# A change to a kernel

A Trainium2 kernel in Tile. Each change is traced through the code before it is run; then its result is given, and at the end why.

## The inputs

From the reference program:

~~~python
kernel_name = 'mk_gnn_resnorm_d2_gnn_r16_25a2c8'
~~~

The reference program's inputs, by name, type and shape:

~~~text
x: float32 [3125, 256]
src: int32 [103125]
dst: int32 [103125]
L0_gnn_Wq: float32 [256, 256]
L0_gnn_bq: float32 [256]
L0_gnn_Wk: float32 [256, 256]
L0_gnn_bk: float32 [256]
L0_gnn_Wv: float32 [256, 256]
L0_gnn_bv: float32 [256]
L0_gnn_Wp: float32 [256, 256]
L0_gnn_bp: float32 [256]
L0_gnn_ln_g: float32 [256]
L0_gnn_ln_b: float32 [256]
L0_gnn_W1: float32 [1024, 256]
L0_gnn_b1: float32 [1024]
L0_gnn_W2: float32 [256, 1024]
L0_gnn_b2: float32 [256]
L1_gnn_W_s: float32 [256, 256]
L1_gnn_W_t: float32 [256, 256]
L1_gnn_W_attn: float32 [1, 256]
L1_gnn_W_fc: float32 [256, 256]
L1_gnn_b_fc: float32 [256]
~~~

## The kernel

This version passes the check below. Parts that the changes do not touch are left out, as marked.

~~~python
import math
from contextlib import ExitStack
import concourse.bass as bass
import concourse.tile as tile
from concourse import mybir
from concourse.bass import ds
from concourse._compat import with_exitstack
F32 = mybir.dt.float32
F32R = mybir.dt.float32r
BF16 = mybir.dt.bfloat16
I32 = mybir.dt.int32
AF = mybir.ActivationFunctionType
OP = mybir.AluOpType
AX = mybir.AxisListType
PSUM = bass.MemoryType.PSUM
DRAM = bass.MemoryType.DRAM
EXP_LN = "natural_log_exp_and_others"
P = 128
NB = 125
H = 8
HD = 32
EPS = 1e-5
CLIP = 10.0
DEN_LO = 1e-25
DEN_HI = 1e30
EMAX = 75.0
def col(ap1d):
    return ap1d.rearrange("(p o) -> p o", o=1)
@with_exitstack
def tile_gnn(ctx: ExitStack, tc: tile.TileContext, x, src, dst,
# ... lines 31 to 33 left out
    N, C = x.shape
    E = src.shape[0]
    FF = W1.shape[0]
    NW = N // NB
    EB = E // NB
    SL = CAP * P
    NS = NW * CAP
    NHI = -(-N // P)
    H3 = 3 * NHI
    KC = C // P
    FC = FF // P
    TW = C + 2
    SW = 2 * C + 2
    QS = 1.0 / math.sqrt(HD)
    SCLIP = CLIP * math.sqrt(HD)
    assert NW * NB == N and EB * NB == E and KC == 2 and CAP % 2 == 0 and SL <= E
    const = ctx.enter_context(tc.tile_pool(name="const", bufs=1))
    dram = ctx.enter_context(tc.tile_pool(name="dram", bufs=1, space=DRAM))
    ctx.enter_context(tc.manual_schedule())
    kv_d = dram.tile([N, 2 * C], F32, name="kv_d")
    drow_d = dram.tile([NW, SL], BF16, name="drow_d")
    lrow_d = dram.tile([NW, SL], BF16, name="lrow_d")
    tab_d = dram.tile([N, SW], F32, name="tab_d")
    t_d = dram.tile([N, 2 * TW], F32, name="t_d")
    xe_d = dram.tile([NW, P, CAP, C], F32, name="xe_d")
    ident = const.tile([P, P], F32, name="ident")
    jp = const.tile([P, P], I32, name="jp")
    nc.gpsimd.iota(jp, pattern=[[1, P]], base=0, channel_multiplier=-1)
    nc.vector.tensor_scalar(ident, jp, 0.0, None, op0=OP.is_equal)
    iota_f = const.tile([P, P], F32, name="iota_f")
    nc.gpsimd.iota(iota_f, pattern=[[1, P]], base=0, channel_multiplier=0,
                   allow_small_or_imprecise_dtypes=True)
    iota_b = const.tile([P, P], BF16, name="iota_b")
    nc.vector.tensor_copy(iota_b, iota_f)
    iota_p = const.tile([P, 1], F32, name="iota_p")
    nc.gpsimd.iota(iota_p, pattern=[[0, 1]], base=0, channel_multiplier=1,
                   allow_small_or_imprecise_dtypes=True)
    wbase = const.tile([P, NW], F32, name="wbase")
    nc.gpsimd.iota(wbase, pattern=[[NB, NW]], base=0, channel_multiplier=0,
                   allow_small_or_imprecise_dtypes=True)
    ones_c = const.tile([P, 1], F32, name="ones_c")
    nc.vector.memset(ones_c, 1.0)
    ones_r = const.tile([1, P], F32, name="ones_r")
    nc.vector.memset(ones_r, 1.0)
    eps_c = const.tile([P, 1], F32, name="eps_c")
    nc.vector.memset(eps_c, EPS)
    c15 = const.tile([P, 1], F32, name="c15")
    nc.vector.memset(c15, 1.5)
    identb = const.tile([P, P], BF16, name="identb")
    nc.vector.tensor_copy(identb, ident)
    WkvT = const.tile([P, KC, 2 * C], F32, name="WkvT")
    WqT = const.tile([P, KC, C], F32, name="WqT")
    WpT = const.tile([P, KC, C], F32, name="WpT")
    W1T = const.tile([P, KC, FF], F32, name="W1T")
    W2T = const.tile([P, FC, C], F32, name="W2T")
    WsT = const.tile([P, KC, C], F32, name="WsT")
    WtT = const.tile([P, KC, TW], F32, name="WtT")
    WfcT = const.tile([P, KC, C], F32, name="WfcT")
    brow = const.tile([1, 4, C], F32, name="brow")
    b1p = const.tile([P, FC], F32, name="b1p")
    wat = const.tile([P, C], F32, name="wat")
    srcI = const.tile([P, NS], I32, name="srcI")
    rel = const.tile([P, NS], F32, name="rel")
    inw = const.tile([P, NS], F32, name="inw")
    flags = const.tile([1, 4], F32, name="flags")
    nc.vector.memset(flags, 0.0)
    def transpose_weight(wn, rows, dst_of, ps_pool, pool):
        R = rows // P
        cols = wn.shape[2]
        for k in range(cols // P):
            for r0 in range(0, R, 4):
                n = min(4, R - r0)
                ps = ps_pool.tile([P, 4, P], F32, name="wtp", bufs=2)
                for r in range(n):
                    nc.tensor.transpose(ps[:, r, :], wn[:, r0 + r, k * P:(k + 1) * P], ident)
                nc.scalar.activation(dst_of(k, r0 * P, n * P),
                                     ps[:, :n, :].rearrange("p r c -> p (r c)"), AF.Copy)
    with tc.tile_pool(name="su", bufs=2) as su, tc.tile_pool(name="sups", bufs=2, space=PSUM) as sups:
        def load_w(W, name):
            rows, cols = W.shape
            t = su.tile([P, rows // P, cols], F32, name=name, bufs=1)
            nc.sync.dma_start(t, W.rearrange("(r p) c -> p r c", p=P))
            return t
        dstI = su.tile([NB, EB], I32, name="dstI", bufs=1)
        nc.sync.dma_start(dstI, dst.rearrange("(p e) -> p e", p=NB))
        wk_n = load_w(Wk, "wk_n")
        wv_n = load_w(Wv, "wv_n")
        xin = su.tile([NB, NW, C], F32, name="xin", bufs=1)
        xv = x.rearrange("(w p) c -> p w c", p=NB)
        w0 = 0
        while w0 < NW:
            w1 = min(NW, w0 + 5)
            nc.sync.dma_start(xin[:, w0:w1, :], xv[:, w0:w1, :])
            w0 = w1
        bkv = su.tile([NB, 2, C], F32, name="bkv", bufs=1)
        nc.scalar.dma_start(bkv[:, 0, :], bk.partition_broadcast(NB))
        nc.scalar.dma_start(bkv[:, 1, :], bv.partition_broadcast(NB))
        for i, b in enumerate((bq, bp, b2, b_fc)):
            nc.scalar.dma_start(brow[:, i, :], b.rearrange("(o c) -> o c", o=1))
        nc.scalar.dma_start(wat, W_attn[0].partition_broadcast(P))
        transpose_weight(wk_n, C, lambda k, l, n: WkvT[:, k, l:l + n], sups, su)
        transpose_weight(wv_n, C, lambda k, l, n: WkvT[:, k, C + l:C + l + n], sups, su)
        dstF = su.tile([NB, EB], F32, name="dstF", bufs=1)
        nc.vector.tensor_copy(dstF, dstI)
        cnt = su.tile([NB, NW], F32, name="cnt", bufs=1)
        nc.vector.memset(cnt, 0.0)
        scr = su.tile([NB, EB], F32, name="scr", bufs=1)
        for w in range(1, NW):
            nc.vector.tensor_scalar(scr, dstF, float(NB * w), 0.0, op0=OP.is_lt, op1=OP.add,
                                    accum_out=cnt[:, w:w + 1])
        pso = sups.tile([1, NW], F32, name="misc", bufs=1)
        nc.tensor.matmul(pso, ones_c[:NB], cnt, start=True, stop=True)
        offI = su.tile([1, NW], I32, name="offI", bufs=1)
        nc.vector.tensor_scalar(offI, pso, float(E - SL), None, op0=OP.min)
        WG = 5
        for g0 in range(0, NW, WG):
            g1 = min(NW, g0 + WG)
            n = g1 - g0
            si = su.tile([CAP, WG, P], I32, name="si")
            di = su.tile([CAP, WG, P], I32, name="di")
# ... lines 154 to 157 left out
            sf = su.tile([CAP, WG, P], F32, name="sf")
            df = su.tile([CAP, WG, P], F32, name="df")
# ... lines 160 to 163 left out
            db = su.tile([CAP, WG, P], BF16, name="db")
            nc.vector.tensor_copy(db[:, :n], df[:, :n])
            nc.sync.dma_start(drow_d[g0:g1].rearrange("w (j p) -> j w p", p=P), db[:, :n])
            lI = su.tile([CAP, WG, P], I32, name="lI")
            nc.vector.tensor_scalar(lI[:, :n], si[:, :n], P - 1, None, op0=OP.bitwise_and)
            lb = su.tile([CAP, WG, P], BF16, name="lb")
            nc.vector.tensor_copy(lb[:, :n], lI[:, :n])
            nc.sync.dma_start(lrow_d[g0:g1].rearrange("w (j p) -> j w p", p=P), lb[:, :n])
            ps = sups.tile([P, 2, WG * CAP], F32, name="idxp", bufs=1)
# ... lines 173 to 178 left out
        for w in range(NW):
            if w % 2 == 0:
                m = min(2, NW - w)
                psx = sups.tile([P, 2, KC, NB], F32, name="psx")
                for i in range(m):
# ... lines 184 to 186 left out
                xT = su.tile([P, 2, KC, NB], F32, name="xT")
                nc.scalar.activation(xT[:, :m], psx[:, :m], AF.Copy)
            ps = sups.tile([NB, 2 * C], F32, name="pskv")
            for k in range(KC):
                nc.tensor.matmul(ps, xT[:, w % 2, k, :], WkvT[:, k, :], start=(k == 0), stop=(k == KC - 1))
            kvt = su.tile([NB, 2 * C], F32, name="kvt", bufs=3)
            nc.vector.tensor_tensor(kvt, ps, bkv.rearrange("p a c -> p (a c)"), op=OP.add)
            nc.scalar.dma_start(kv_p[:, w, :], kvt)
        nc.vector.tensor_scalar(inw, rel, 0.0, float(NB - 1), op0=OP.max, op1=OP.min)
        nc.vector.tensor_tensor(inw, inw, rel, op=OP.is_equal)
        cov = su.tile([P, 1], F32, name="cov", bufs=1)
        nc.vector.tensor_reduce(cov, inw, AX.X, OP.add)
        psc = sups.tile([1, 1], F32, name="misc", bufs=1)
        nc.tensor.matmul(psc, ones_c, cov, start=True, stop=True)
        nc.vector.tensor_scalar(flags[:, 0:1], psc, float(E), None, op0=OP.not_equal)
        wn = load_w(Wq, "wq_n")
        transpose_weight(wn, C, lambda k, l, n: WqT[:, k, l:l + n], sups, su)
        wn = load_w(Wp, "wp_n")
        transpose_weight(wn, C, lambda k, l, n: WpT[:, k, l:l + n], sups, su)
        wn = load_w(W1, "w1_n")
        transpose_weight(wn, FF, lambda k, l, n: W1T[:, k, l:l + n], sups, su)
        wn = su.tile([P, KC, FF], F32, name="w2_n", bufs=1)
# ... lines 209 to 214 left out
        wn = load_w(W_fc, "wf_n")
        transpose_weight(wn, C, lambda k, l, n: WfcT[:, k, l:l + n], sups, su)
        cols = su.tile([P, KC, 3], F32, name="cols", bufs=1)
        nc.scalar.dma_start(cols[:, :, 0], ln_g.rearrange("(k p) -> p k", p=P))
        nc.scalar.dma_start(cols[:, :, 1], ln_b.rearrange("(k p) -> p k", p=P))
        nc.scalar.dma_start(cols[:, :, 2], W_attn[0].rearrange("(k p) -> p k", p=P))
        b1c = su.tile([P, FC], F32, name="b1c", bufs=1)
        nc.scalar.dma_start(b1c, b1.rearrange("(f p) -> p f", p=P))
        psb = sups.tile([P, FC], F32, name="misc", bufs=1)
        for f in range(FC):
            for k in range(KC):
                nc.tensor.matmul(psb[:, f:f + 1], W1T[:, k, f * P:(f + 1) * P], cols[:, k, 1:2],
                                 start=(k == 0), stop=(k == KC - 1))
        nc.vector.tensor_tensor(b1p, psb, b1c, op=OP.add)
        for k in range(KC):
            nc.vector.tensor_scalar(W1T[:, k, :], W1T[:, k, :], cols[:, k, 0:1], None, op0=OP.mult)
        psu = sups.tile([P, KC], F32, name="misc", bufs=1)
        for k in range(KC):
# ... lines 233 to 235 left out
        nc.vector.memset(WtT[:, :, C:], 0.0)
        nc.vector.tensor_scalar(WtT[:, :, C], psu, 0.2, None, op0=OP.mult)
    def copy_act(o, i):
        nc.scalar.activation(o, i, AF.Copy)
    def layer_norm(pool, xin_, o):
        st = pool.tile([NB, 6], F32, name="lst")
        nc.vector.bn_stats(st, xin_)
        mv = pool.tile([NB, 2], F32, name="lmv")
        nc.vector.bn_aggr(mv, st)
        yield
        r = pool.tile([NB, 6], F32, name="lrr")
# ... lines 247 to 254 left out
        yield
        nc.vector.tensor_scalar(o, xin_, mv[:, 0:1], r[:, 5:6], op0=OP.subtract, op1=OP.mult)
        yield
    def transpose_rows(pool, pp, xin_, name):
        ps = pp.tile([P, KC, NB], F32, name="np", bufs=2)
        for k in range(KC):
            nc.tensor.transpose(ps[:, k, :], xin_[:, k * P:(k + 1) * P], ident[:NB, :NB])
        t = pool.tile([P, KC, NB], F32, name=name)
        copy_act(t, ps)
        return t
    def make_q(pool, pp, xw):
        xT = transpose_rows(pool, pp, xw, "qxT")
        yield None
        ps = pp.tile([NB, C], F32, name="np", bufs=2)
        for k in range(KC):
            nc.tensor.matmul(ps, xT[:, k, :], WqT[:, k, :], start=(k == 0), stop=False)
        nc.tensor.matmul(ps, ones_r[:, :NB], brow[:, 0, :], start=False, stop=True)
        q2 = pool.tile([NB, 2, C], F32, name="q2")
        nc.scalar.activation(q2[:, 0, :].bitcast(F32R), ps, AF.Copy)
        nc.vector.tensor_tensor(q2[:, 1, :].bitcast(F32R), ps, q2[:, 0, :], op=OP.subtract)
        yield q2
    def expand(ps, ohT, q2):
        nc.tensor.matmul(ps, ohT.bitcast(F32R), q2[:, 0, :].bitcast(F32R), start=True, stop=False)
        nc.tensor.matmul(ps, ohT.bitcast(F32R), q2[:, 1, :].bitcast(F32R), start=False, stop=True)
    def node_phase(pool, pp, acc, xw, tab_dst, t_dst):
        rd = pool.tile([NB, H], F32, name="rd")
        nc.vector.tensor_scalar(rd, acc[:, C:], 1e-6, None, op0=OP.max)
        nc.vector.reciprocal(rd, rd)
        wvn = pool.tile([NB, C], F32, name="wvn")
        nc.vector.tensor_tensor(wvn.rearrange("p (h d) -> p h d", h=H),
                                acc[:, :C].rearrange("p (h d) -> p h d", h=H),
                                rd[:, :, None].to_broadcast([NB, H, HD]), op=OP.mult)
        yield
        wT = transpose_rows(pool, pp, wvn, "nT")
        yield
        ps = pp.tile([NB, C], F32, name="np", bufs=2)
        for k in range(KC):
            nc.tensor.matmul(ps, wT[:, k, :], WpT[:, k, :], start=(k == 0), stop=False)
        nc.tensor.matmul(ps, ones_r[:, :NB], brow[:, 1, :], start=False, stop=True)
        xr = pool.tile([NB, C], F32, name="xr")
        nc.vector.tensor_tensor(xr, ps, xw, op=OP.add)
        yield
        xh = pool.tile([NB, C], F32, name="xh")
        yield from layer_norm(pool, xr, xh)
        nc.vector.tensor_tensor(xr, xr, xw, op=OP.add)
        hT = transpose_rows(pool, pp, xh, "nT")
        yield
        g = pool.tile([P, FC, NB], F32, name="gel")
        pss = []
        for f0 in range(0, FC, 4):
            ps = pp.tile([P, 4, P], F32, name="np", bufs=2)
# ... lines 306 to 313 left out
            nc.scalar.activation(g[:, f, :], pss[f // 4][:, f % 4, :NB], AF.Gelu, bias=b1p[:, f:f + 1])
        nc.scalar.preload_act_table_set(EXP_LN)
        yield
        ps = pp.tile([NB, C], F32, name="np", bufs=2)
        nc.tensor.matmul(ps, ones_r[:, :NB], brow[:, 2, :], start=True, stop=False)
        for f in range(FC):
            nc.tensor.matmul(ps, g[:, f, :], W2T[:, f, :], start=False, stop=(f == FC - 1))
            if f % 2:
                yield
        nc.vector.tensor_tensor(xr, ps, xr, op=OP.add)
        row = pool.tile([NB, SW], F32, name="row")
        yield from layer_norm(pool, xr, row[:, TW:])
        x1T = transpose_rows(pool, pp, row[:, TW:], "nT")
        yield
        pss = pp.tile([NB, C], F32, name="np", bufs=2)
# ... lines 329 to 331 left out
        pst = pp.tile([NB, TW], F32, name="np", bufs=2)
# ... lines 333 to 335 left out
        th = pool.tile([NB, 2, TW], F32, name="th")
        nc.scalar.activation(th[:, 0, :].bitcast(F32R), pst, AF.Copy)
        yield
        nc.vector.tensor_tensor(pss, pst[:, :C], row[:, :C], op=OP.add)
        nc.vector.tensor_tensor(th[:, 1, :].bitcast(F32R), pst, th[:, 0, :], op=OP.subtract)
        sl = pool.tile([NB, 1], F32, name="sl")
        nc.vector.scalar_tensor_tensor(wvn, pss, 0.0, wat[:NB], op0=OP.max, op1=OP.mult, accum_out=sl)
        nc.vector.scalar_tensor_tensor(row[:, C:C + 1], sl, -0.8, pst[:, C:C + 1],
                                       op0=OP.mult, op1=OP.subtract)
        nc.vector.memset(row[:, C + 1:C + 2], 0.0)
        nc.sync.dma_start(tab_dst, row)
        nc.sync.dma_start(t_dst, th.rearrange("p a c -> p (a c)"))
        yield
    def final_phase(pool, pp, agg, x1, out_dst):
        ag = pool.tile([NB, C], F32, name="ag")
        copy_act(ag, agg)
        yield
        aT = transpose_rows(pool, pp, ag, "aT")
        yield
        ps = pp.tile([NB, C], F32, name="np", bufs=2)
        for k in range(KC):
            nc.tensor.matmul(ps, aT[:, k, :], WfcT[:, k, :], start=(k == 0), stop=False)
        nc.tensor.matmul(ps, ones_r[:, :NB], brow[:, 3, :], start=False, stop=True)
        y = pool.tile([NB, C], F32, name="y")
        nc.vector.tensor_tensor(y, ps, x1, op=OP.add)
        o = pool.tile([NB, C], F32, name="o")
        yield from layer_norm(pool, y, o)
        nc.sync.dma_start(out_dst, o)
        yield
    def run_all(gen):
        r = None
        for v in gen:
            r = v
        return r
    def gather(o, table, idx):
        nc.gpsimd.indirect_dma_start(out=o, out_offset=None, in_=table,
                                     in_offset=bass.IndirectOffsetOnAxis(ap=idx, axis=0))
# ... lines 373 to 376 left out
    PR = CAP // 2
    class Background:
        def __init__(self):
            self.gens = []
        def add(self, gen):
            self.gens.append(gen)
            return gen
        def tick(self):
            if self.gens and next(self.gens[0], self) is self:
                self.gens.pop(0)
        def finish(self, gen):
            while gen in self.gens:
                self.tick()
        def drain(self):
            while self.gens:
                self.tick()
    GB = 4
    GROUPS = [(w, b, min(GB, CAP - b)) for w in range(NW) for b in range(0, CAP, GB)]
    GPW = -(-CAP // GB)
    def target_onehot(pool, w, o):
        rb = pool.tile([NB, SL], BF16, name="rb", bufs=1)
        nc.sync.dma_start(rb, drow_d[w].partition_broadcast(NB))
        yield
        nc.vector.tensor_scalar(o, rb, iota_p[:NB], None, op0=OP.is_equal)
        yield
    def fast_l0():
        with tc.tile_pool(name="l0", bufs=2) as pool, \
                tc.tile_pool(name="l0n", bufs=2) as npool, \
                tc.tile_pool(name="l0p", bufs=2, space=PSUM) as pp:
            Q, DT, XW, KVP, WVT, OT, OH, ACC, SC, ST = {}, {}, {}, {}, {}, {}, {}, {}, {}, {}
            NG = len(GROUPS)
            bg = Background()
            def prologue(w):
                XW[w] = npool.tile([NB, C], F32, name="xw", bufs=3)
                nc.sync.dma_start(XW[w], x_w[w])
                DT[w] = pool.tile([NB, SL], BF16, name="dt")
                yield from target_onehot(pool, w, DT[w])
                for v in make_q(npool, pp, XW[w]):
                    Q[w] = v
                    yield
            def issue_gather(i):
                w, b0, n = GROUPS[i]
                KVP[i] = pool.tile([P, GB, 2 * C], F32, name="kvp", bufs=4)
                for a in range(n):
                    c = w * CAP + b0 + a
                    gather(KVP[i][:, a, :], kv_d[:, :], srcI[:, c:c + 1])
            def onehot_t(i):
                w, b0, n = GROUPS[i]
                OT[i] = pool.tile([NB, GB * P], F32, name="ot", bufs=3)
                nc.scalar.activation(OT[i][:, :n * P].bitcast(F32R), DT[w][:, b0 * P:(b0 + n) * P], AF.Copy)
            def score_mm(i):
                w, b0, n = GROUPS[i]
                SC[i] = pp.tile([P, GB, C], F32, name="qe")
                for a in range(n):
                    expand(SC[i][:, a, :], OT[i][:, a * P:(a + 1) * P], Q[w])
            def onehot(i):
                w, b0, n = GROUPS[i]
                ps = pp.tile([P, GB, P], BF16, name="tp", bufs=1)
                for a in range(n):
                    nc.tensor.transpose(ps[:, a, :NB], DT[w][:, (b0 + a) * P:(b0 + a + 1) * P], identb[:NB, :NB])
                OH[i] = pool.tile([P, GB, P], F32, name="oh", bufs=4)
                copy_act(OH[i][:, :n, :NB], ps[:, :n, :NB])
            def products(i):
                n = GROUPS[i][2]
                ST[i] = pool.tile([P, GB, C], F32, name="pr")
                nc.vector.tensor_tensor(ST[i][:, :n], SC[i][:, :n], KVP[i][:, :n, :C], op=OP.mult)
            def head_sums(i):
                n = GROUPS[i][2]
                s = pool.tile([P, GB, H], F32, name="s", bufs=3)
                nc.vector.tensor_reduce(s[:, :n], ST[i][:, :n].rearrange("p a (h d) -> p a h d", h=H), AX.X, OP.add)
                ST[i] = s
            def exps(i):
                n = GROUPS[i][2]
                s = ST[i]
                nc.vector.tensor_scalar(s[:, :n], s[:, :n], SCLIP, -SCLIP, op0=OP.min, op1=OP.max)
                WVT[i] = pool.tile([P, GB, C + H], F32, name="wv", bufs=3)
                nc.scalar.activation(WVT[i][:, :n, C:], s[:, :n], AF.Exp, scale=QS)
            def weigh(i):
                n = GROUPS[i][2]
                wv = WVT[i]
                nc.vector.tensor_tensor(
                    wv[:, :n, :C].rearrange("p a (h d) -> p a h d", h=H),
                    KVP[i][:, :n, C:].rearrange("p a (h d) -> p a h d", h=H),
                    wv[:, :n, C:, None].to_broadcast([P, n, H, HD]), op=OP.mult)
            def segsum(i, lo, hi):
                w, b0, n = GROUPS[i]
                if b0 == 0 and lo == 0:
                    ACC[w] = pp.tile([NB, C + H], F32, name="acc", bufs=1)
                for a in range(lo, min(hi, n)):
                    nc.tensor.matmul(ACC[w], OH[i][:, a, :NB], WVT[i][:, a, :],
                                     start=(b0 + a == 0), stop=(b0 + a == CAP - 1))
                if lo < n <= hi and b0 + n == CAP:
                    g = node_phase(npool, pp, ACC[w], XW[w], tab_w[w], t_w[w])
                    next(g)
                    bg.add(g)
            nc.scalar.preload_act_table_set(EXP_LN)
            PRO = {0: bg.add(prologue(0))}
            bg.finish(PRO[0])
            AH = 3
            for i in range(min(AH, NG)):
                issue_gather(i)
            onehot_t(0)
            onehot_t(1)
            score_mm(0)
            onehot(0)
            for i in range(NG + 2):
                w, b0, n = GROUPS[min(i, NG - 1)]
                live = i < NG
                if live and b0 == 0 and w + 1 < NW:
                    PRO[w + 1] = bg.add(prologue(w + 1))
                if i + 2 < NG:
                    w2 = GROUPS[i + 2][0]
                    if w2 != w:
                        bg.finish(PRO[w2])
                    onehot_t(i + 2)
                if live:
                    products(i)
                if i >= 2:
                    segsum(i - 2, 0, 2)
                bg.tick()
                if live:
                    head_sums(i)
                if i >= 2:
                    segsum(i - 2, 2, GB)
                bg.tick()
                if 1 <= i <= NG:
                    weigh(i - 1)
                if i + AH < NG:
                    issue_gather(i + AH)
                if i + 1 < NG:
                    score_mm(i + 1)
                bg.tick()
                if live:
                    exps(i)
                if i + 1 < NG:
                    onehot(i + 1)
                bg.tick()
            bg.drain()
    wE = const.tile([P, NS], F32, name="wE")
    hib = const.tile([P, NHI * 0 + NS], BF16, name="hib")
    lof = const.tile([P, NS], F32, name="lof")
    rd3 = const.tile([P, 3, NHI], BF16, name="rd3")
    def split3(pool, o, v, tmp, shape):
        nc.vector.tensor_copy(o[0], v)
        nc.vector.tensor_tensor(tmp, v, o[0], op=OP.subtract)
        nc.vector.tensor_copy(o[1], tmp)
        nc.vector.tensor_tensor(tmp, tmp, o[1], op=OP.subtract)
        nc.vector.tensor_copy(o[2], tmp)
    def hi_onehot(pool, w):
        oh = pool.tile([P, CAP, NHI], BF16, name="ohh")
        nc.vector.tensor_tensor(oh, hib[:, w * CAP:(w + 1) * CAP, None].to_broadcast([P, CAP, NHI]),
                                iota_b[:, None, :NHI].to_broadcast([P, CAP, NHI]), op=OP.is_equal)
        return oh
    def fast_l1a():
        with tc.tile_pool(name="la", bufs=2) as pool, \
                tc.tile_pool(name="lap", bufs=2, space=PSUM) as pp, \
                tc.tile_pool(name="lad", bufs=1, space=PSUM) as pd:
            hI = pool.tile([P, NS], I32, name="hI", bufs=1)
# ... lines 535 to 538 left out
            den = pd.tile([P, H3], F32, name="den")
            NP_ = NW * PR
            SR, OT, TH, R, E2 = {}, {}, {}, {}, {}
            def prologue(w):
                TH[w] = pool.tile([NB, 2, TW], F32, name="th")
                nc.sync.dma_start(TH[w].rearrange("p a c -> p (a c)"), t_w[w])
                rb = pool.tile([NB, SL], BF16, name="rb", bufs=1)
                nc.sync.dma_start(rb, drow_d[w].partition_broadcast(NB))
                R[w] = pool.tile([P, CAP], F32, name="R")
                E2[w] = pool.tile([P, CAP], F32, name="E2")
                yield
                ot = pool.tile([NB, SL], F32, name="ot")
                OT[w] = ot
                n = 4
                st = SL // n
                for i in range(n):
                    nc.vector.tensor_scalar(ot[:, i * st:(i + 1) * st].bitcast(F32R),
                                            rb[:, i * st:(i + 1) * st], iota_p[:NB], None,
                                            op0=OP.is_equal)
                    yield
            def issue_gather(i):
                SR[i] = pool.tile([P, 2, SW], F32, name="sr", bufs=6)
                w, j = divmod(i, PR)
                for a in range(2):
                    b = w * CAP + 2 * j + a
                    gather(SR[i][:, a, :], tab_d[:, :], srcI[:, b:b + 1])
            def block(i):
# ... lines 566 to 568 left out
                ps = pp.tile([P, 2, 512], F32, name="z")
                for a in range(2):
                    b = 2 * j + a
                    oh = OT[w][:, b * P:(b + 1) * P].bitcast(F32R)
                    nc.tensor.matmul(ps[:, a, :TW], oh, TH[w][:, 0, :].bitcast(F32R), start=True, stop=False)
                    nc.tensor.matmul(ps[:, a, :TW], oh, TH[w][:, 1, :].bitcast(F32R), start=False, stop=False)
                    nc.tensor.matmul(ps[:, a, :TW], ident, sr[:, a, :TW], start=False, stop=True)
                for a in range(2):
                    junk = pool.tile([P, C], BF16, name="junk")
                    nc.vector.scalar_tensor_tensor(junk, ps[:, a, :C], 0.0, wat, op0=OP.max, op1=OP.mult,
                                                   accum_out=R[w][:, 2 * j + a:2 * j + a + 1])
                nc.scalar.activation(E2[w][:, 2 * j:2 * j + 2], ps[:, :, C], AF.Copy)
            def window_end(w):
                s = slice(w * CAP, (w + 1) * CAP)
                e = pool.tile([P, CAP], F32, name="e")
                nc.vector.scalar_tensor_tensor(e, R[w], 0.8, E2[w], op0=OP.mult, op1=OP.add)
                nc.vector.tensor_scalar(e, e, EMAX, None, op0=OP.min)
                ex = pool.tile([P, CAP], F32, name="ex")
                nc.scalar.activation(ex, e, AF.Exp)
                oh = hi_onehot(pool, w)
                yield
                nc.vector.tensor_tensor(wE[:, s], ex, inw[:, s], op=OP.mult)
                w3 = pool.tile([P, CAP, 3], BF16, name="w3")
                split3(pool, [w3[:, :, k] for k in range(3)], wE[:, s], ex, None)
                yield
                r3 = pool.tile([P, CAP, 3, NHI], BF16, name="r3")
                for k in range(3):
                    nc.vector.tensor_tensor(r3[:, :, k, :], oh, w3[:, :, k:k + 1].to_broadcast([P, CAP, NHI]),
                                            op=OP.mult)
                    yield
                for b in range(CAP):
                    lo = pool.tile([P, P], BF16, name="lo", bufs=3)
                    nc.vector.tensor_scalar(lo, iota_b, lof[:, w * CAP + b:w * CAP + b + 1], None,
                                            op0=OP.is_equal)
                    nc.tensor.matmul(den, lo, r3[:, b].rearrange("p a c -> p (a c)"),
                                     start=(w == 0 and b == 0), stop=(w == NW - 1 and b == CAP - 1))
                    if b % 2:
                        yield
            run_all(prologue(0))
            bg = []
            AH = 4
            for i in range(min(AH, NP_)):
                issue_gather(i)
            for i in range(NP_):
                w, j = divmod(i, PR)
                if j == 2 and w + 1 < NW:
                    bg.append(prologue(w + 1))
                if i + AH < NP_:
# ... lines 617 to 629 left out
            d1 = pool.tile([P, NHI], F32, name="d1", bufs=1)
            nc.vector.tensor_copy(d1, den[:, :NHI])
            nc.vector.tensor_tensor(d1, d1, den[:, NHI:2 * NHI], op=OP.add)
            nc.vector.tensor_tensor(d1, d1, den[:, 2 * NHI:], op=OP.add)
            nid = pool.tile([P, NHI], F32, name="nid", bufs=1)
            nc.gpsimd.iota(nid, pattern=[[P, NHI]], base=0, channel_multiplier=1,
                           allow_small_or_imprecise_dtypes=True)
            nc.vector.tensor_scalar(nid, nid, float(N), None, op0=OP.is_ge)
            nc.vector.tensor_tensor(d1, d1, nid, op=OP.add)
            ok = pool.tile([P, 2, NHI], F32, name="ok", bufs=1)
            nc.vector.tensor_scalar(ok[:, 0], d1, DEN_LO, None, op0=OP.is_ge)
            nc.vector.tensor_scalar(ok[:, 1], d1, DEN_HI, None, op0=OP.is_le)
            okc = pool.tile([P, 1], F32, name="okc", bufs=1)
            nc.vector.tensor_reduce(okc, ok.rearrange("p a c -> p (a c)"), AX.X, OP.add)
            pso = pd.tile([1, 1], F32, name="pso")
            nc.tensor.matmul(pso, ones_c, okc, start=True, stop=True)
            nc.vector.tensor_scalar(flags[:, 1:2], pso, float(2 * P * NHI), None, op0=OP.not_equal)
            nc.vector.tensor_scalar(d1, d1, DEN_LO, None, op0=OP.max)
            rdn = pool.tile([P, NHI], F32, name="rdn", bufs=1)
            nc.vector.reciprocal(rdn, d1)
            split3(pool, [rd3[:, k, :] for k in range(3)], rdn, d1, None)
    def fast_l1b():
        G = 6
        with tc.tile_pool(name="lb", bufs=2) as pool, \
                tc.tile_pool(name="lbp", bufs=2, space=PSUM) as pp:
            AL, X1 = {}, {}
            def prologue(w):
                X1[w] = pool.tile([NB, C], F32, name="x1", bufs=3)
                nc.sync.dma_start(X1[w], tab_w[w][:, TW:])
                rb = pool.tile([P, SL], BF16, name="rb")
                nc.sync.dma_start(rb, lrow_d[w].partition_broadcast(P))
                oh = hi_onehot(pool, w)
                yield
                ot = pool.tile([P, SL], BF16, name="ot")
                nc.vector.tensor_scalar(ot, rb, iota_p, None, op0=OP.is_equal)
                yield
                rE = pool.tile([P, CAP], F32, name="rE")
                for b0 in range(0, CAP, G):
                    n = min(G, CAP - b0)
                    ps = pp.tile([P, G, 3, NHI], F32, name="rp")
                    for b in range(n):
                        nc.tensor.matmul(ps[:, b].rearrange("p a c -> p (a c)"), ot[:, (b0 + b) * P:(b0 + b + 1) * P],
                                         rd3.rearrange("p a c -> p (a c)"), start=True, stop=True)
                    m = pool.tile([P, G, 3, NHI], F32, name="m")
                    nc.vector.tensor_tensor(m[:, :n], ps[:, :n],
                                            oh[:, b0:b0 + n, None, :].to_broadcast([P, n, 3, NHI]),
                                            op=OP.mult)
                    nc.vector.tensor_reduce(rE[:, b0:b0 + n], m[:, :n].rearrange("p b a c -> p b (a c)"), AX.X, OP.add)
                    yield
                AL[w] = pool.tile([P, CAP], F32, name="al")
                nc.vector.tensor_tensor(AL[w], rE, wE[:, w * CAP:(w + 1) * CAP], op=OP.mult)
                yield
            BL = 4
            bg = []
            run_all(prologue(0))
            for w in range(NW):
                if w + 1 < NW:
                    bg.append(prologue(w + 1))
                acc = pp.tile([NB, C], F32, name="acc")
                for b0 in range(0, CAP, BL):
                    n = min(BL, CAP - b0)
                    xe = pool.tile([P, BL, C], F32, name="xe", bufs=4)
                    nc.sync.dma_start(xe[:, :n, :], xe_d[w][:, b0:b0 + n, :])
                    for b in range(b0, b0 + n):
                        A = pool.tile([P, P], F32, name="A", bufs=4)
                        c = w * CAP + b
                        nc.vector.tensor_scalar(A[:, :NB], iota_f[:, :NB], rel[:, c:c + 1], AL[w][:, b:b + 1],
                                                op0=OP.is_equal, op1=OP.mult)
                        nc.tensor.matmul(acc, A[:, :NB], xe[:, b - b0, :], start=(b == 0), stop=(b == CAP - 1))
# ... lines 699 to 708 left out
    def general():
        e_d = dram.tile([E], F32, name="e_d")
        m_d = dram.tile([N, 2], F32, name="m_d")
        def advance(wb):
            nc.vector.tensor_scalar(wb, wb, float(NB), None, op0=OP.add)
        def edge_ids(pool, j):
            ids = pool.tile([NB, 2], I32, name="ids")
            nc.sync.dma_start(ids[:, 0:1], col(src[ds(j * NB, NB)]))
            nc.sync.dma_start(ids[:, 1:2], col(dst[ds(j * NB, NB)]))
            return ids
        def one_hot(pool, oh, ids, wb):
            rl = pool.tile([NB, 1], F32, name="rl")
            nc.vector.tensor_tensor(rl, ids, wb, op=OP.subtract)
            nc.vector.tensor_scalar(oh, iota_f[:NB, :NB], rl, None, op0=OP.is_equal)
            return rl
        with tc.tile_pool(name="g0", bufs=1) as pool, tc.tile_pool(name="g0p", bufs=1, space=PSUM) as pp:
            wb = pool.tile([NB, 1], F32, name="wb")
            nc.vector.memset(wb, 0.0)
            oh = pool.tile([P, NB], F32, name="oh")
            nc.vector.memset(oh, 0.0)
            with tc.For_i(0, NW, 1) as w:
                xw = pool.tile([NB, C], F32, name="xw")
                nc.sync.dma_start(xw, x[ds(w * NB, NB), :])
                q2 = run_all(make_q(pool, pp, xw))
                acc = pool.tile([NB, C + H], F32, name="acc")
                nc.vector.memset(acc, 0.0)
                with tc.For_i(0, EB, 1) as j:
                    ids = edge_ids(pool, j)
                    kvp = pool.tile([NB, 2 * C], F32, name="kvp")
                    gather(kvp, kv_d[:, :], ids[:, 0:1])
                    one_hot(pool, oh[:NB], ids[:, 1:2], wb)
                    pt = pp.tile([NB, P], F32, name="pt")
                    nc.tensor.transpose(pt, oh, ident)
                    ohT = pool.tile([NB, P], F32, name="ohT")
                    nc.scalar.activation(ohT.bitcast(F32R), pt, AF.Copy)
                    pq = pp.tile([P, C], F32, name="pq")
                    expand(pq, ohT, q2)
                    pr = pool.tile([NB, C], F32, name="pr")
                    nc.vector.tensor_tensor(pr, pq[:NB], kvp[:, :C], op=OP.mult)
                    s = pool.tile([NB, H], F32, name="s")
                    nc.vector.tensor_reduce(s, pr.rearrange("p (h d) -> p h d", h=H), AX.X, OP.add)
                    nc.vector.tensor_scalar(s, s, SCLIP, -SCLIP, op0=OP.min, op1=OP.max)
                    wv = pool.tile([NB, C + H], F32, name="wv")
# ... lines 752 to 755 left out
                    pa = pp.tile([NB, C + H], F32, name="pa")
# ... lines 757 to 760 left out
        with tc.tile_pool(name="g1", bufs=1) as pool, tc.tile_pool(name="g1p", bufs=1, space=PSUM) as pp:
            with tc.For_i(0, EB, 1) as j:
                ids = edge_ids(pool, j)
                sr = pool.tile([NB, SW], F32, name="sr")
                gather(sr, tab_d[:, :], ids[:, 0:1])
                tg = pool.tile([NB, 2 * TW], F32, name="tg")
                gather(tg, t_d[:, :], ids[:, 1:2])
                z = pool.tile([NB, TW], F32, name="z")
                nc.vector.tensor_tensor(z, tg[:, :TW], tg[:, TW:], op=OP.add)
                nc.vector.tensor_tensor(z, z, sr[:, :TW], op=OP.add)
                junk = pool.tile([NB, C], F32, name="junk")
                r = pool.tile([NB, 1], F32, name="r")
                nc.vector.scalar_tensor_tensor(junk, z[:, :C], 0.0, wat[:NB], op0=OP.max, op1=OP.mult,
                                               accum_out=r)
                e = pool.tile([NB, 1], F32, name="e")
                nc.vector.scalar_tensor_tensor(e, r, 0.8, z[:, C:C + 1], op0=OP.mult, op1=OP.add)
                nc.sync.dma_start(col(e_d[ds(j * NB, NB)]), e)
            wb = pool.tile([NB, 1], F32, name="wb")
            nc.vector.memset(wb, 0.0)
            oh = pool.tile([NB, NB], F32, name="oh")
            rm = pool.tile([NB, NB], F32, name="rm")
            den = pool.tile([NB, 1], F32, name="den")
            mrow = pool.tile([NB, NB], F32, name="mrow")
            def edge_scores(j):
                ids = edge_ids(pool, j)
                e = pool.tile([NB, 1], F32, name="e")
                nc.sync.dma_start(e, col(e_d[ds(j * NB, NB)]))
                return ids, e
            with tc.For_i(0, NW, 1) as w:
                nc.vector.memset(rm, -3e38)
                with tc.For_i(0, EB, 1) as j:
                    ids, e = edge_scores(j)
                    one_hot(pool, oh, ids[:, 0:1], wb)
                    u = pool.tile([NB, NB], F32, name="u")
# ... lines 795 to 797 left out
                pt = pp.tile([NB, NB], F32, name="pt")
                nc.tensor.transpose(pt, rm, ident[:NB, :NB])
                md = pool.tile([NB, 2], F32, name="md")
                nc.vector.tensor_reduce(md[:, 0:1], pt, AX.X, OP.max)
                pm = pp.tile([NB, NB], F32, name="pm")
# ... lines 803 to 805 left out
                with tc.For_i(0, EB, 1) as j:
                    ids, e = edge_scores(j)
                    one_hot(pool, oh, ids[:, 0:1], wb)
                    u = pool.tile([NB, NB], F32, name="u")
                    me = pool.tile([NB, 1], F32, name="me")
                    nc.vector.scalar_tensor_tensor(u, oh, 1.0, mrow, op0=OP.mult, op1=OP.mult, accum_out=me)
                    nc.vector.tensor_scalar(e, e, me, 0.0, op0=OP.subtract, op1=OP.min)
                    ex = pool.tile([NB, 1], F32, name="ex")
                    nc.scalar.activation(ex, e, AF.Exp)
                    pd = pp.tile([NB, 1], F32, name="pd")
# ... lines 816 to 821 left out
            wb = pool.tile([NB, 1], F32, name="wb2")
            nc.vector.memset(wb, 0.0)
            acc = pool.tile([NB, C], F32, name="acc")
            with tc.For_i(0, NW, 1) as w:
                nc.vector.memset(acc, 0.0)
                x1 = pool.tile([NB, C], F32, name="x1")
                nc.sync.dma_start(x1, tab_d[ds(w * NB, NB), TW:])
                with tc.For_i(0, EB, 1) as j:
                    ids, e = edge_scores(j)
                    sr = pool.tile([NB, SW], F32, name="sr")
                    gather(sr, tab_d[:, :], ids[:, 0:1])
                    mg = pool.tile([NB, 2], F32, name="mg")
                    gather(mg, m_d[:, :], ids[:, 0:1])
                    al = pool.tile([NB, 1], F32, name="al")
# ... lines 836 to 839 left out
                    A = pool.tile([NB, NB], F32, name="A")
                    nc.vector.tensor_scalar(A, oh, al, None, op0=OP.mult)
                    pa = pp.tile([NB, C], F32, name="pa")
# ... lines 843 to 849 left out
    bad = const.tile([1, 2], I32, name="bad")
# ... lines 851 to 854 left out
_INS = ['x', 'src', 'dst', 'L0_gnn_Wq', 'L0_gnn_bq', 'L0_gnn_Wk', 'L0_gnn_bk', 'L0_gnn_Wv', 'L0_gnn_bv',
        'L0_gnn_Wp', 'L0_gnn_bp', 'L0_gnn_ln_g', 'L0_gnn_ln_b', 'L0_gnn_W1', 'L0_gnn_b1', 'L0_gnn_W2',
        'L0_gnn_b2', 'L1_gnn_W_s', 'L1_gnn_W_t', 'L1_gnn_W_attn', 'L1_gnn_W_fc', 'L1_gnn_b_fc']
def kernel(**inputs):
# ... lines 859 to 863 left out
    for name in _INS:
        a = _np.ascontiguousarray(inputs[name])
        arrays[f"in_{name}"] = a
        args.append(nc.dram_tensor(f"in_{name}", a.shape, mybir.dt.from_np(a.dtype), kind="ExternalInput").ap())
    shape = arrays["in_x"].shape
    args.append(nc.dram_tensor("out_0", shape, F32, kind="ExternalOutput").ap())
# ... lines 870 to 874 left out
~~~

## The check

Each version is built for the chip and then run in the instruction-level simulator with its race detector on. The run must end, and the outputs must be finite and agree with the reference within bounds. A version can fail by a data race, a semaphore race, a deadlock, NaN or inf, wrong values, a read of memory that it has not written, or a refusal by the build. The simulator fills memory that was never written with NaN and refuses most reads of bytes that still belong to an earlier tile. Tile gives a tile its slot at its first write; tiles of one tag take their slots in the order in which the code first writes them, while other ready work may be reordered; a deadlock over slots is found when the kernel is built.

## Change 1, to the kernel above

~~~diff
--- before.py
+++ after.py
@@ -68,13 +68,15 @@
     iota_p = const.tile([P, 1], F32, name="iota_p")
     nc.gpsimd.iota(iota_p, pattern=[[0, 1]], base=0, channel_multiplier=1,
                    allow_small_or_imprecise_dtypes=True)
+    iota_n = const.tile([P, 1], F32, name="iota_n")
+    nc.vector.tensor_scalar(iota_n, iota_p, -1.0, 1.0, op0=OP.mult, op1=OP.add)
     wbase = const.tile([P, NW], F32, name="wbase")
     nc.gpsimd.iota(wbase, pattern=[[NB, NW]], base=0, channel_multiplier=0,
                    allow_small_or_imprecise_dtypes=True)
     ones_c = const.tile([P, 1], F32, name="ones_c")
     nc.vector.memset(ones_c, 1.0)
-    ones_r = const.tile([1, P], F32, name="ones_r")
-    nc.vector.memset(ones_r, 1.0)
+    ones_r = const.tile([2, P], F32, name="ones_r")
+    nc.vector.tensor_scalar(ones_r.bitcast(F32R), iota_f[:2], 0.0, None, op0=OP.is_ge)
     eps_c = const.tile([P, 1], F32, name="eps_c")
     nc.vector.memset(eps_c, EPS)
     c15 = const.tile([P, 1], F32, name="c15")
@@ -89,7 +91,7 @@
     WsT = const.tile([P, KC, C], F32, name="WsT")
     WtT = const.tile([P, KC, TW], F32, name="WtT")
     WfcT = const.tile([P, KC, C], F32, name="WfcT")
-    brow = const.tile([1, 4, C], F32, name="brow")
+    brow = const.tile([2, 4, C], F32, name="brow")
     b1p = const.tile([P, FC], F32, name="b1p")
     wat = const.tile([P, C], F32, name="wat")
     srcI = const.tile([P, NS], I32, name="srcI")
@@ -128,9 +130,15 @@
         bkv = su.tile([NB, 2, C], F32, name="bkv", bufs=1)
         nc.scalar.dma_start(bkv[:, 0, :], bk.partition_broadcast(NB))
         nc.scalar.dma_start(bkv[:, 1, :], bv.partition_broadcast(NB))
+        bro = su.tile([2, 2, 4, C], F32, name="bro", bufs=1)
         for i, b in enumerate((bq, bp, b2, b_fc)):
-            nc.scalar.dma_start(brow[:, i, :], b.rearrange("(o c) -> o c", o=1))
+            nc.scalar.dma_start(bro[:, 0, i, :], b.partition_broadcast(2))
         nc.scalar.dma_start(wat, W_attn[0].partition_broadcast(P))
+        nc.vector.tensor_copy(bro[:, 1].bitcast(F32R), bro[:, 0])
+        nc.vector.scalar_tensor_tensor(bro[:, 0], bro[:, 1], -1.0, bro[:, 0], op0=OP.mult, op1=OP.add)
+        nc.vector.tensor_scalar(bro[:, 0], bro[:, 0], iota_p[:2], None, op0=OP.mult)
+        nc.vector.tensor_scalar(bro[:, 1], bro[:, 1], iota_n[:2], None, op0=OP.mult)
+        nc.vector.tensor_tensor(brow.bitcast(F32R), bro[:, 0], bro[:, 1], op=OP.add)
         transpose_weight(wk_n, C, lambda k, l, n: WkvT[:, k, l:l + n], sups, su)
         transpose_weight(wv_n, C, lambda k, l, n: WkvT[:, k, C + l:C + l + n], sups, su)
         dstF = su.tile([NB, EB], F32, name="dstF", bufs=1)
@@ -262,13 +270,16 @@
         t = pool.tile([P, KC, NB], F32, name=name)
         copy_act(t, ps)
         return t
+    def biased(pp, i):
+        np_ = pp.tile([P, C], F32, name="np", bufs=2)
+        nc.tensor.matmul(np_, ones_r.bitcast(F32R), brow[:, i, :].bitcast(F32R), start=True, stop=False)
+        return np_[:NB]
     def make_q(pool, pp, xw):
         xT = transpose_rows(pool, pp, xw, "qxT")
         yield None
-        ps = pp.tile([NB, C], F32, name="np", bufs=2)
+        ps = biased(pp, 0)
         for k in range(KC):
-            nc.tensor.matmul(ps, xT[:, k, :], WqT[:, k, :], start=(k == 0), stop=False)
-        nc.tensor.matmul(ps, ones_r[:, :NB], brow[:, 0, :], start=False, stop=True)
+            nc.tensor.matmul(ps, xT[:, k, :], WqT[:, k, :], start=False, stop=(k == KC - 1))
         q2 = pool.tile([NB, 2, C], F32, name="q2")
         nc.scalar.activation(q2[:, 0, :].bitcast(F32R), ps, AF.Copy)
         nc.vector.tensor_tensor(q2[:, 1, :].bitcast(F32R), ps, q2[:, 0, :], op=OP.subtract)
@@ -287,10 +298,9 @@
         yield
         wT = transpose_rows(pool, pp, wvn, "nT")
         yield
-        ps = pp.tile([NB, C], F32, name="np", bufs=2)
+        ps = biased(pp, 1)
         for k in range(KC):
-            nc.tensor.matmul(ps, wT[:, k, :], WpT[:, k, :], start=(k == 0), stop=False)
-        nc.tensor.matmul(ps, ones_r[:, :NB], brow[:, 1, :], start=False, stop=True)
+            nc.tensor.matmul(ps, wT[:, k, :], WpT[:, k, :], start=False, stop=(k == KC - 1))
         xr = pool.tile([NB, C], F32, name="xr")
         nc.vector.tensor_tensor(xr, ps, xw, op=OP.add)
         yield
@@ -314,8 +324,7 @@
             nc.scalar.activation(g[:, f, :], pss[f // 4][:, f % 4, :NB], AF.Gelu, bias=b1p[:, f:f + 1])
         nc.scalar.preload_act_table_set(EXP_LN)
         yield
-        ps = pp.tile([NB, C], F32, name="np", bufs=2)
-        nc.tensor.matmul(ps, ones_r[:, :NB], brow[:, 2, :], start=True, stop=False)
+        ps = biased(pp, 2)
         for f in range(FC):
             nc.tensor.matmul(ps, g[:, f, :], W2T[:, f, :], start=False, stop=(f == FC - 1))
             if f % 2:
@@ -352,10 +361,9 @@
         yield
         aT = transpose_rows(pool, pp, ag, "aT")
         yield
-        ps = pp.tile([NB, C], F32, name="np", bufs=2)
+        ps = biased(pp, 3)
         for k in range(KC):
-            nc.tensor.matmul(ps, aT[:, k, :], WfcT[:, k, :], start=(k == 0), stop=False)
-        nc.tensor.matmul(ps, ones_r[:, :NB], brow[:, 3, :], start=False, stop=True)
+            nc.tensor.matmul(ps, aT[:, k, :], WfcT[:, k, :], start=False, stop=(k == KC - 1))
         y = pool.tile([NB, C], F32, name="y")
         nc.vector.tensor_tensor(y, ps, x1, op=OP.add)
         o = pool.tile([NB, C], F32, name="o")
@@ -416,13 +424,13 @@
                     yield
             def issue_gather(i):
                 w, b0, n = GROUPS[i]
-                KVP[i] = pool.tile([P, GB, 2 * C], F32, name="kvp", bufs=4)
+                KVP[i] = pool.tile([P, GB, 2 * C], F32, name="kvp", bufs=6)
                 for a in range(n):
                     c = w * CAP + b0 + a
                     gather(KVP[i][:, a, :], kv_d[:, :], srcI[:, c:c + 1])
             def onehot_t(i):
                 w, b0, n = GROUPS[i]
-                OT[i] = pool.tile([NB, GB * P], F32, name="ot", bufs=3)
+                OT[i] = pool.tile([NB, GB * P], F32, name="ot", bufs=4)
                 nc.scalar.activation(OT[i][:, :n * P].bitcast(F32R), DT[w][:, b0 * P:(b0 + n) * P], AF.Copy)
             def score_mm(i):
                 w, b0, n = GROUPS[i]
@@ -434,7 +442,7 @@
                 ps = pp.tile([P, GB, P], BF16, name="tp", bufs=1)
                 for a in range(n):
                     nc.tensor.transpose(ps[:, a, :NB], DT[w][:, (b0 + a) * P:(b0 + a + 1) * P], identb[:NB, :NB])
-                OH[i] = pool.tile([P, GB, P], F32, name="oh", bufs=4)
+                OH[i] = pool.tile([P, GB, P], F32, name="oh", bufs=2)
                 copy_act(OH[i][:, :n, :NB], ps[:, :n, :NB])
             def products(i):
                 n = GROUPS[i][2]
@@ -449,7 +457,7 @@
                 n = GROUPS[i][2]
                 s = ST[i]
                 nc.vector.tensor_scalar(s[:, :n], s[:, :n], SCLIP, -SCLIP, op0=OP.min, op1=OP.max)
-                WVT[i] = pool.tile([P, GB, C + H], F32, name="wv", bufs=3)
+                WVT[i] = pool.tile([P, GB, C + H], F32, name="wv", bufs=5)
                 nc.scalar.activation(WVT[i][:, :n, C:], s[:, :n], AF.Exp, scale=QS)
             def weigh(i):
                 n = GROUPS[i][2]
@@ -475,41 +483,39 @@
             AH = 3
             for i in range(min(AH, NG)):
                 issue_gather(i)
-            onehot_t(0)
-            onehot_t(1)
+            for i in range(3):
+                onehot_t(i)
             score_mm(0)
-            onehot(0)
-            for i in range(NG + 2):
+            for i in range(NG + 3):
+                live = i < NG
                 w, b0, n = GROUPS[min(i, NG - 1)]
-                live = i < NG
-                if live and b0 == 0 and w + 1 < NW:
+                if live and b0 == 3 * GB and w + 1 < NW:
                     PRO[w + 1] = bg.add(prologue(w + 1))
-                if i + 2 < NG:
-                    w2 = GROUPS[i + 2][0]
+                if i + 3 < NG:
+                    w2 = GROUPS[i + 3][0]
                     if w2 != w:
                         bg.finish(PRO[w2])
-                    onehot_t(i + 2)
+                    onehot_t(i + 3)
+                if i + 1 < NG:
+                    score_mm(i + 1)
                 if live:
                     products(i)
-                if i >= 2:
-                    segsum(i - 2, 0, 2)
                 bg.tick()
+                if i >= 3:
+                    segsum(i - 3, 0, 2)
                 if live:
                     head_sums(i)
-                if i >= 2:
-                    segsum(i - 2, 2, GB)
                 bg.tick()
-                if 1 <= i <= NG:
-                    weigh(i - 1)
+                if i >= 3:
+                    segsum(i - 3, 2, GB)
+                if 2 <= i < NG + 2:
+                    onehot(i - 2)
+                    weigh(i - 2)
                 if i + AH < NG:
                     issue_gather(i + AH)
-                if i + 1 < NG:
-                    score_mm(i + 1)
                 bg.tick()
                 if live:
                     exps(i)
-                if i + 1 < NG:
-                    onehot(i + 1)
                 bg.tick()
             bg.drain()
     wE = const.tile([P, NS], F32, name="wE")
~~~

### Trace

**Step 1. Inventory in diff order.**
- `iota_n` [P,1] is added and computed on Vector from `iota_p`.
- `ones_r` grows to [2,P] and is written through F32R from `iota_f[:2]`.
- `brow` grows to [2,4,C].
- `bro` [2,2,4,C] is added in `su`, with four broadcast DMAs and five Vector instructions.
- `biased` is a new helper: a [P,C] tile of tag `np`, one F32R matmul with start, and a return of `np_[:NB]`.
- `make_q`, two places in `node_phase`, and `final_phase` open their group with `biased`.
- Slots: `kvp` 4 to 6, `ot` 3 to 4, `oh` 4 to 2, `wv` 3 to 5.
- The loop in `fast_l0` is re-skewed: `onehot_t` 3 ahead, `score_mm(i+1)` before `products(i)`, `onehot` and `weigh` at i-2, `segsum` at i-3, prologue at `b0 == 3 * GB`, trip count NG+3.

**Step 2. Bias rows.** `iota_n` is 1-p: partition 0 holds 1 and partition 1 holds 0; `iota_p` holds 0 and 1. Both partitions of `bro[:, 0]` are filled by `partition_broadcast(2)`. `bro[:, 1]` becomes hi = round(b), and `scalar_tensor_tensor` makes `bro[:, 0]` = b - hi. After the two scalings, row 0 has only hi and row 1 only lo. `brow.bitcast(F32R)` receives hi+0 and 0+lo. The matmul sums both rows with weight 1, giving hi + round(lo), close to fp32. Are the in-place operands a hazard? Input and output coincide element for element, with no shifted overlap, so the halves in a 2-port mode read each element before it is replaced. All SBUF inputs start at partition 0, so no two start in different quadrants.

**Step 3. `ones_r`.** Its source `iota_f` is written by GpSimd a few lines earlier under that name, and all its values are at least 0, so `is_ge` gives 1.0 on both rows. Printed uses of `ones_r[:, :NB]` were four and all four are replaced. Whether an omitted line uses it cannot be seen.

**Step 4. Accumulation in `biased`.** The first matmul has start=True, K=2, and writes 128 partitions by 256 columns, 1024 bytes in one bank. The following fp32 matmuls write 125 partitions with start=False. Does the wider start harm anything? The Trainium skill's PSUM page says a start clears the bits of the whole bank in the written quadrants and then sets those of its outputs; partitions 0-124 are therefore set and the later ones add. Columns 0-255 are the same. Partitions 125-127 are never read, because `np_[:NB]` is returned. In `make_q`, k=0 has start=False and k=1 stop=True; in the `FC` loop the last f stops. Mixing F32R and fp32 in a group also appears in `block`, whose arithmetic is the same addition into fp32 PSUM. Both F32R operands were produced through F32R outputs. The `np` tag already had [P,4,P], one full bank, so its size does not grow.

**Step 5. PSUM in `fast_l0`.** `qe` is 4*256*4 = 4096 bytes, 2 banks by 2 slots = 4; `np` 2; `tp` 1; `acc` 1. The total is 8 of 8, with no PSUM slot count changed.

**Step 6. Slots, middle trip i=10.** Order: OT[13], SC[11], products(10), segsum(7) first half, head_sums(10), segsum(7) second half, onehot(8), weigh(8), gather(13), exps(10).
- `ot`, 4 slots: OT[13] takes OT[9]'s, read by score_mm(9) at trip 8. Free.
- `qe`, 2 slots: SC[11] takes SC[9]'s, read by products(9) at trip 9. Free.
- `oh`, 2 slots: OH[8] takes OH[6]'s, read by segsum(6) at trip 9. Free, so the reduction is covered.
- `kvp`, 6 slots: KVP[13] takes KVP[7]'s, last read by weigh(7) at trip 9. Free.
- `wv`, 5 slots: WVT[10] takes WVT[5]'s, read by segsum(5) at trip 8. Free.
- `pr` and `s` are consumed by head_sums and exps in their own trip.

**Step 7. First and last trips.** Before the loop: OT[0..2], SC[0], KVP[0..2]. Trip 0 makes OT[3], SC[1], products(0), exps(0). Trip 2 makes OH[0] and weigh(0). Trip 3 runs segsum(0), which has OH[0] and the weighed WVT[0]. At i=NG+1, `2 <= i < NG + 2` admits weigh(NG-1) and onehot(NG-1). At i=NG+2, segsum(NG-1) runs and adds the last node phase; `bg.drain()` finishes it. No group is skipped.

**Step 8. Window buffers.** `dt` has 2 slots. The last group of w is transposed by `onehot` at index 1 of window w+1. Prologue(w+2), which rewrites that slot, is added at index 3 of w+1. Free; starting at b0==0 would have been too early. ACC[w] is closed at index 2 of w+1, and `next(g)` issues its reads (`rd`, `wvn`) at once; ACC[w+1] first starts at index 3. The one `acc` slot is enough. `xw` has 3 slots: node_phase(w) enters the queue at index 2, ahead of prologue(w+2) at index 3, so XW[w] is finished before the third successor needs its slot. Q[w] is last read by `score_mm` before prologue(w+2) exists.

**Step 9. Does PRO[w+1] exist when asked for?** `w2 != w` first holds at index GPW-3, and creation is at index 3. This requires GPW >= 6, hence CAP >= 22 for even CAP. With CAP=24: at index 3, `bg.add` comes first, then `bg.finish(PRO[w2])` in the same trip; correct. With CAP=18 or 20, GPW is 5 and index 2 would look up a missing key. CAP is set in omitted lines. The printed shapes do not fix it, so this stays a dependence, not a finding.

**Step 10. SBUF.** `fast_l0` grows by 2*8192 + 2048 - 2*2048 + 2*4224 = 22784 bytes per partition; `su` gains 8192 for `bro`. CAP is unseen, so the total cannot be formed. `kvp` at 48 KiB and `wv` at about 21 KiB are the largest, and nothing printed shows the limit being crossed.

**Step 11. Weighing.** Every new read has its writer earlier in program order, and every changed slot count covers its lifetime. The riskiest new accesses are `oh` with 2 slots, closed by segsum(i-3) standing before onehot(i-2), and `dt` with 2, closed by `b0 == 3 * GB`. What remains is the unseen CAP in step 9, which would stop the build if below 22, and then the SBUF total. The forecast is that the version passes.

Verdict before the run: it passes the check (chance of passing: 77 in 100).

### Result

The version passed the check.

## Why change 1 passed

A near version deadlocked:

~~~text
DeadlockException: Deadlock detected!
Tile dt_1464 (needed by I-1471, InstTensorScalarPtr from kernel.py::408) is waiting for a slot of tag 'dt' (without tag= or offset=, a tile's tag is its name) of pool 'l0' (bufs=2); all of that tag's slots are held by dt_1011, dt_1096.
Tile kvp_1535 (needed by I-1538, InstDMACopy from kernel.py::379) is waiting for a slot of tag 'kvp' (without tag= or offset=, a tile's tag is its name) of pool 'l0' (bufs=6); all of that tag's slots are held by kvp_1271, kvp_1314, kvp_1351, kvp_1390, kvp_1433, kvp_1482.
If the tiles on a line above must be live at the same time, raise bufs= for their tag or give some of them another tag.
[cut]
~~~

From that version to this one:

~~~diff
--- before.py
+++ after.py
@@ -490,5 +490,5 @@
                 live = i < NG
                 w, b0, n = GROUPS[min(i, NG - 1)]
-                if live and b0 == 0 and w + 1 < NW:
+                if live and b0 == 3 * GB and w + 1 < NW:
                     PRO[w + 1] = bg.add(prologue(w + 1))
                 if i + 3 < NG:
~~~

The tightest place is the `dt` tag, which has two slots. The change delays `onehot` to `onehot(i - 2)`, so the last two groups of window w are transposed from `DT[w]` at group indices 0 and 1 of window w+1. `prologue(w + 2)` writes the `dt` tile that takes that slot. The new condition `b0 == 3 * GB` adds it at index 3, after both reads.

The near version added it at `b0 == 0`. Walked by hand, its first tick loads `rb` and its second, placed before `onehot(i - 2)`, writes the third `dt`. That instruction, `dt_1464` in I-1471, waits while `dt_1011` and `dt_1096` hold both slots. Window 0's slot cannot be released before transposes that the code issues later.

Those are likely blocked because `weigh` and later Vector work stand behind the waiting instruction, and `segsum` on TensorE, ahead of the last transposes, needs `weigh`. The `kvp_1535` line fits: six `kvp` slots stay held because `weigh` does not proceed. The message names the tags and holders, not this chain. The deciding rule is the slot rule together with the code order that `tc.manual_schedule()` keeps on each engine: a slot is taken at first write, as the check's text says, and freed only when its holder's last access is done.

On a chip. No chip run of this version is shown, and a pass in the simulator leaves that open.

The trace in hindsight. The forecast was right. Step 8 decided it: it placed the last `dt` read at index 1 of window w+1 and the rewriting prologue at index 3, and said that starting at `b0==0` was too early, which is what the near version's run shows. Step 11 gives a wrong reason for `oh`: OH[i-2] takes the slot of OH[i-4], whose reader segsum(i-4) was issued in the trip before, so the order of segsum(i-3) and onehot(i-2) within a trip is not what makes two slots enough; step 6 has it right. Recounted: PSUM 8 banks, SBUF growth 22784 bytes, and each slot reuse of step 6. The pass settles step 9's doubt, since a `GPW` below 6 with a following window would fail the lookup of `PRO[w2]`, and step 10's space doubt. Steps 3, 9 and 10 rested partly on left-out lines.

To carry over. When a change to a software pipeline delays the readers of a two-slot tile, find the trip of the last delayed read and check that the background generator writing the tile two windows later is added after it, yet early enough for its own first use.
